# A change to a kernel

A Trainium2 kernel in raw Bass. Each change is traced through the code before it is run; then its result is given, and at the end why.

## The inputs

From the reference program:

~~~python
kernel_name = 'mk_adaln_d1_jaxref_r4_df1b01'
~~~

The reference program's inputs, by name, type and shape:

~~~text
L0_attn_x: float32 [4, 2048, 512]
L0_attn_Wqkv: float32 [1536, 512]
L0_attn_bqkv: float32 [1536]
L0_attn_Wo: float32 [512, 512]
L0_attn_bo: float32 [512]
L0_ffn_gate_weight: float32 [128, 512]
L0_ffn_gate_up_proj: float32 [48, 384, 512]
L0_ffn_down_proj: float32 [48, 512, 192]
L0_ffn_old_to_new: int32 [128]
L0_c: float32 [4, 512]
L0_wmod: float32 [512, 3072]
~~~

## The kernel

This version passes the check below. Parts that the changes do not touch are left out, as marked.

~~~python
from contextlib import ExitStack
import numpy as np
import concourse.bass as bass
from concourse import mybir
F32 = mybir.dt.float32
F32R = mybir.dt.float32r
BF16 = mybir.dt.bfloat16
I32 = mybir.dt.int32
ALU = mybir.AluOpType
ACT = mybir.ActivationFunctionType
AX = mybir.AxisListType
P = 128
NB, T, C, H, HD = 4, 2048, 512, 16, 32
KT = C // P
CH = 512
NCH = T // CH
TPC = CH // P
NT = T // P
GH = P // HD
NG = H // GH
NTOK = NB * T
NOLD, NEW, TOPK = 128, 48, 8
CAP, INTER = 192, 192
HALF = CAP // 2
# ... lines 25 to 27 left out
EPS = 1e-5
# ... lines 29 to 35 left out
K_I48, K_A16, K_B16, K_P1, K_BD, K_DUM, K_T4, K_MH = 640, 688, 704, 720, 721, 729, 745, 749
KEPT = 753
K_U, K_ONE, K_MT = KEPT, KEPT + 128, KEPT + 256
NK = 1265
ONE = 1
# ... lines 41 to 71 left out
TILES, UNITS = plan()
NTILE, NU = len(TILES), len(UNITS)
# ... lines 74 to 76 left out
NR = len(ROUNDS)
NPT, NSM, LAG = 12, 3, 3
N_JOIN = 2 * NCH - 1
NS1 = NS2 = 3
NCK = NCH * NG
# ... lines 82 to 94 left out
def front():
# ... lines 96 to 103 left out
    for i, step in enumerate(tiles(2)):
# ... lines 105 to 112 left out
    for n in range(NCK):
        j, g = divmod(n, NG)
        out += [("proj", n, 0), ("proj", n, 1), ("shuffle", n), ("mul", n, 0), ("mul", n, 1)]
        if n:
            out += [("high", n - 1), ("split", n - 1)]
        out += [("vproj", j, g)] + spread[n] + [("sum", n)]
    return out + [("high", NCK - 1), ("split", NCK - 1), ("second",)]
# ... lines 120 to 125 stand in the diff
    for i in range(LAST_CHUNK, NTILE):
        beside[(i - LAST_CHUNK) // 4].append(("max", 0, i))
    beside[4] += [("most", 0, 1), ("row", 0, 1), ("negated", 0, 1)]
    for hh in range(1, H):
        at = NU * (hh - 1) + TILES_FROM
        for i in range(NTILE):
            beside[at + i * NU // NTILE].append(("max", hh, i))
            if i in (FIRST_HALF - 1, NTILE - 1):
                half, n = int(i >= FIRST_HALF), at + i * NU // NTILE
                beside[n + 1].append(("most", hh, half))
                beside[n + 2].insert(0, ("row", hh, half))
                closing[n + 2].append(("negated", hh, half))
# ... lines 138 to 156 stand in the diff
            out.append(("score", *divmod(n, NU)))
        out += due[n]
        if n < NU * H:
            out += beside[n]
        out += closing[n]
    return out
NV, NPT_B = NR * H, 2 * NU * H
def moved(nn):
    return 16 * sum(3 if m % NCH == 0 else 4 for m in range(nn % 2, nn + 1, 2))
STEPS = front() + stream()
USES = [step for step in STEPS if step[0] in ("max", "row")]
EMPTIED = {step: n + 1 for n, step in enumerate(step for step in STEPS if step[0] in ("max", "vproj"))}
FIRST = [step for step in STEPS if step[0] in ("turn", "proj", "vproj")]
N_USE, N_ROW, N_DVE, N_FIRST, N_V = len(USES), 2 * H, len(EMPTIED), len(FIRST), NT
N_QT = N_FIRST - N_V
NFB = 5
# ... lines 173 to 189 stand in the diff
        out.append(("place", j))
    return out + [("slot", NCH - 1)]
TERMS = ((0, 0), (1, 0), (0, 1))
ROUTING = routing()
TURNED = [step for step in ROUTING if step[0] in ("turn", "back", "old", "place")]
N_TURNED = len(TURNED)
# ... lines 196 to 210 left out
def adaln_block(nc, x, wqkv, bqk, bv, wo, bo, cT, wmod, gwT, o2n_col, o2n_row, wgu, wdn, cos, sin, kst, out):
    with ExitStack() as ctx:
# ... lines 213 to 221 left out
        otd = dram("otd", [NB, NG, P, T])
# ... lines 223 to 234 left out
        K = place("consts", [P, KEPT], F32)
# ... lines 236 to 258 left out
        den = place("den", [P, T], F32)
        OT_AT = at[0]
        ot = place("ot", [P, T], F32)
# ... lines 262 to 284 left out
        o1 = place("o1", [P, T], F32)
        o2 = place("o2", [P, T], F32)
# ... lines 287 to 313 left out
        wot = place("wot", [P, KT, C], F32)
        gwt = place("gwt", [P, KT, NOLD], F32)
        rows = place("rows", [P, 2, C], F32)
        otc = place("otc", [P, 2, NG - 1, CH], F32)
        xc = place("xc", [P, 2, TPC, C], F32)
        assert at[0] <= C_END
        at[0] = PHASE
        x1 = place("x1", [P, 2, TPC, C], F32)
        xn = place("xn", [P, TPC, C], F32)
# ... lines 323 to 339 left out
        stC = place("stC", [P, TPC, 6], F32)
        mvC = place("mvC", [P, TPC, 2], F32)
        rsC = place("rsC", [P, TPC], F32)
        nmC = place("nmC", [P, TPC], F32)
# ... lines 344 to 363 left out
        PS = ctx.enter_context(nc.psum_tensor("PS", [P, 8, 512], F32))
# ... lines 365 to 399 left out
        varC_ready = sem("varC_ready")
        rsC_done = sem("rsC_done")
# ... lines 402 to 416 left out
        mt_ready = sem("mt_ready")
        mrow_in = [sem("mrow_in0"), sem("mrow_in1")]
        s2_ready = sem("s2_ready")
# ... lines 420 to 423 left out
        joined = sem("joined")
        o_moved = [sem("o_moved0"), sem("o_moved1")]
        den_inv = sem("den_inv")
        ot_ready = [sem("ot_ready%d" % j) for j in range(NCH)]
        ot_out = [sem("ot_out%d" % j) for j in range(NCH)]
        rows_in = sem("rows_in")
        y_in = [sem("y_in0"), sem("y_in1")]
        c_in = [sem("c_in0"), sem("c_in1")]
        gabo = sem("gabo")
        wo_gated = sem("wo_gated")
        xg_ready = sem("xg_ready")
        y_ps = sem("y_ps")
        y_used = sem("y_used")
        st_done = sem("st_done")
        ag_done = sem("ag_done")
        x1_out = [sem("x1_out0"), sem("x1_out1")]
        h2_out = sem("h2_out")
        u_ready = sem("u_ready")
# ... lines 442 to 447 left out
        nm_ready = sem("nm_ready")
# ... lines 449 to 451 left out
        xn_ready = sem("xn_ready")
# ... lines 453 to 488 left out
        def wait_apart(eng, sem, value):
            eng.wait_ge(sem, value if sem in (scat, *xg_in) else ONE + value)
            eng.sem_inc(passed, 1)
# ... lines 492 to 497 left out
        def _(sp):
# ... lines 499 to 509 left out
            for f in range(2):
                rows_of = slice(NTOK + f * HALF, NTOK + (f + 1) * HALF)
# ... lines 512 to 517 left out
            with sp.Fori(0, NB) as b:
# ... lines 519 to 529 left out
                def stack(hh, j, parts):
                    cols = slice(j * CH, (j + 1) * CH)
# ... lines 532 to 548 left out
                def move(hh, j):
                    nn = NCH * hh + j
                    own, cols = slice(hh % GH * HD, (hh % GH + 1) * HD), slice(j * CH, (j + 1) * CH)
                    if hh % GH == 0:
                        wait_apart(sp, ot_out[j], 16 * ((NG - 1) * b + hh // GH))
                    wait_apart(sp, o_free, NCH * H * b + nn + 1)
                    for slot_of, whole in enumerate((ot, o1, o2, den)):
                        if j or slot_of != 2:
                            sp.dma_start(whole[own, cols], od[slot_of * HD:(slot_of + 1) * HD, nn % 2]).then_inc(o_moved[nn % 2], 16)
                def max_row(hh, half):
                    wait_apart(sp, mt_ready, 2 * (H * b + hh) + half + 1)
                    sp.dma_start(QK[3 * HD:3 * HD + 1, hh % 2, 0, half * (T // 2):(half + 1) * (T // 2)].bitcast(F32),
                                 mT[:, half].bitcast(F32)).then_inc(mrow_in[half], 16)
                def output_weights():
                    sp.dma_start(wot[:, :, :], wo).then_inc(rows_in, 16)
                    sp.dma_start(gwt[:, :, :], gwT).then_inc(rows_in, 16)
                    sp.dma_start(rows[:, 0], modd[b, GA * C:(GA + 1) * C].partition_broadcast(P)).then_inc(rows_in, 16)
                    sp.dma_start(rows[:, 1], bo.partition_broadcast(P)).then_inc(rows_in, 16)
                def store_group(g, chunks):
                    for j in chunks:
# ... lines 569 to 574 stand in the diff
                        load_input(j + 2)
                    if g == 1 and 0 < j < NCH - 1:
                        wait_apart(sp, rope_mul, 2 * (NCK * b + NG * j))
# ... lines 578 to 584 left out
                for i in range(2):
                    wait_apart(sp, st_out[i], 16 * (NCK // 2) * (b + 1))
                    wait_apart(sp, v_out[i], 32 * (NCH // 2) * (b + 1))
                for hh in range(1, H + 1):
# ... lines 589 to 601 left out
                    sp.dma_start(table[bass.ds(at, P), GATE:ROW], modd[b, GB * C:(GB + 1) * C].partition_broadcast(P)).then_inc(gb_out, 16)
                    if h == 1 and hh > 1:
                        store_group(g - 1, range(1, NCH - 1))
                    move(hh - 1, 1)
                    if hh < H:
                        max_row(hh, 0)
# ... lines 608 to 645 stand in the diff
                for i in range(2):
                    wait_apart(sp, x1_out[i], 32 * (b + 1))
                wait_apart(sp, h2_out, 64 * (b + 1))
# ... lines 649 to 653 left out
            wait_apart(sp, gb_out, 16 * NB * H)
# ... lines 655 to 674 left out
        def _(pool):
# ... lines 676 to 681 left out
            last.then_inc(w_lower, 1)
            with pool.Fori(0, NB) as b:
                meet(pool, 2 * b + 1)
# ... lines 685 to 690 stand in the diff
                        j = step[1]
                        pool.wait_ge(var_ready, ONE + NCH * b + j + 1)
                        nc.gpsimd.tensor_tensor(rsA[:, :], rsA[:, :], K[:, K_MH:K_MH + TPC], ALU.pow).then_inc(rs_done, 1)
                    elif kind == "lower":
                        _, j, ct = step
# ... lines 696 to 698 left out
                    elif kind == "second":
                        for i in range(2):
                            wait_apart(pool, st_out[i], 16 * (NCK // 2) * (b + 1))
                        wait_apart(pool, valued, N_V * (b + 1))
                        wait_apart(pool, rope_mul, 2 * NCK * (b + 1))
                        nc.gpsimd.memset(QK[3 * HD:3 * HD + 1, 1, 1, :].bitcast(F32), 1.0).then_inc(ones_set, 1)
                        wait_apart(pool, ones_set, 3 * b + 3)
                    elif kind == "mul":
                        _, n, i = step
# ... lines 708 to 712 left out
                        if i == 0:
# ... lines 714 to 716 left out
                            nc.gpsimd.tensor_tensor(t1[:, n % 2], qraw[:, :, :], table_of, ALU.mult).then_inc(rope_mul, 1)
                        else:
                            pool.wait_ge(q_shuf, ONE + chunk + 1)
                            nc.gpsimd.tensor_tensor(qs[:, :, :], qs[:, :, :], table_of, ALU.mult).then_inc(rope_mul, 1)
                    elif kind == "fold":
                        pool.wait_ge(rows_in, ONE + 64 * (b + 1))
                        nc.gpsimd.tensor_tensor(rows[:, 1], rows[:, 0], rows[:, 1], ALU.mult).then_inc(gabo, 1)
# ... lines 724 to 733 stand in the diff
                        at = NR * hh + r
                        pool.wait_ge(exp_done, ONE + NPT_B * b + 2 * NU * hh + tile_at(j, ks[-1]) + 1)
                        if at >= NSM:
                            pool.wait_ge(pv_done, ONE + NV * b + at - NSM + 1)
                        of = [Pt[:, (2 * NU * hh + tile_at(j, k)) % NPT] for k in ks]
                        for i in range(1, len(ks)):
                            first, _ = extent(j, ks[i])
                            total = Sm[:, at % NSM, first:CH]
                            if i == 2:
# ... lines 743 to 772 stand in the diff
                k = u % HELD
                for f in range(2):
                    pool.indirect_dma_start(X[:, k, f, :], None, table[:, :],
                                            bass.IndirectOffsetOnAxis(ap=it[:, u, f:f + 1], axis=0)).then_inc(xg_in[k], 16)
            def serve(ee, u, follow):
                e = TURN * ee + u
                for f in range(2):
                    wait_apart(pool, z_ready, 2 * e + f + 1)
                    pool.indirect_dma_start(out[:, :], bass.IndirectOffsetOnAxis(ap=it[:, u, f:f + 1], axis=0),
                                            z[:, u % HELD, f, :], None, compute_op=ALU.add).then_inc(scat, 16)
# ... lines 783 to 791 left out
        def _(act):
            act.wait_ge(consts_in, ONE + 96)
            nc.scalar.activation(ce[:, :, :], csT[:, :, :], ACT.Exp, scale=-1.0).then_inc(silu_e, 1)
            act.wait_ge(w_in, ONE + 128)
            for k in range(KT):
                last = nc.scalar.activation(W[:, 0, k], Wraw[:, k], ACT.Copy)
# ... lines 798 to 803 stand in the diff
                    if kind == "turn":
                        _, j, ct = step
# ... lines 806 to 808 left out
                        nc.scalar.activation(hraw[:, j % 2, ct], FB[n0 % NFB], ACT.Identity,
                                             bias=modb[:, ct:ct + 1], scale=modb[:, KT + ct:KT + ct + 1]).then_inc(f_act, 1)
                        n0 += 1
                    elif kind == "upper":
                        _, j, ct = step
                        act.wait_ge(f_act, ONE + N_QT * b + taken_by(("turn", j, ct)))
                        nc.scalar.activation(hTu[:, j % 2, ct], hraw[:, j % 2, ct], ACT.Copy).then_inc(h_upper, 1)
                    elif kind == "proj":
                        _, n, i = step
                        act.wait_ge(projected, ONE + 2 * NCK * b + 2 * n + i + 1)
# ... lines 819 to 831 left out
                    elif kind == "copy":
                        _, hh, j = step
                        nn = NCH * hh + j
                        act.wait_ge(pv_done, ONE + NV * b + NR * hh + LAST_ROUND[j] + 1)
                        if nn >= 2:
                            act.wait_ge(o_moved[nn % 2], ONE + moved(NCH * H - 2 + nn % 2) * b + moved(nn - 2))
                        if nn == 0:
                            act.wait_ge(q_lo, ONE + NCK * (b + 1))
                        nc.scalar.activation(od[:, nn % 2], O[j % 2], ACT.Copy).then_inc(o_free, 1)
                    elif kind == "score":
                        _, hh, u = step
                        j, kb = UNITS[u]
                        for i in range(2):
                            t = 2 * (NU * hh + u) + i
                            first, _ = extent(j, kb + i)
                            act.wait_ge(s2_ready, ONE + NPT_B * b + t + 1)
# ... lines 848 to 863 stand in the diff
                            act.wait_ge(l_ps, ONE + ci)
                        wait_apart(act, u_ready, N_TURNED * b + n + 1)
                        nc.scalar.activation(h2T[:, ct, :], PS[:, 2 + n % 2], ACT.Identity, bias=modb[:, 2 * KT + ct:2 * KT + ct + 1],
                                             scale=modb[:, 3 * KT + ct:3 * KT + ct + 1]).then_inc(u_act, 1)
                        n += 1
                    elif kind == "back":
                        t = step[2]
                        act.wait_ge(u_ready, ONE + N_TURNED * b + n + 1)
                        if t == 0:
                            act.wait_ge(h2_out, ONE + 16 * ci)
                        nc.scalar.activation(h2[:, t, :], PS[:, 2 + n % 2], ACT.Copy).then_inc(u_act, 1)
# ... lines 875 to 880 stand in the diff
                        n += 1
                    elif kind == "gate":
# ... lines 883 to 885 left out
            def xt_copy(ee, u):
                e = TURN * ee + u
                for i in range(2):
                    act.wait_ge(xt_ps, ONE + 2 * e + i + 1)
                    nc.scalar.activation(XT[:, u % 2, i], PS[:, i, 0:2 * CAP].rearrange("p (k s) -> p k s", k=2), ACT.Copy).then_inc(xt_sb, 1)
            def exp_gate(ee, u):
# ... lines 892 to 894 left out
                nc.scalar.activation(e1[:, u % 2], gate_up_banks(u)[0], ACT.Exp, scale=-1.0).then_inc(e_ready, 1)
# ... lines 896 to 905 left out
        def _(pe):
            mm = nc.tensor.matmul
            pe.wait_ge(cs_ready, ONE + 1)
            for m in range(6):
                for k in range(KT):
                    last = mm(PS[0:NB, m], csT[:, k, :], wm[:, k, m * C:(m + 1) * C], start=k == 0, stop=k == KT - 1)
                last.then_inc(mod_ps, 1)
            pe.wait_ge(mod_done, ONE + 1)
            for i in range(4 * KT):
                m, ct = (SA, CA1, SB, CB1)[i // KT], i % KT
                last = nc.tensor.transpose(PS[:, 6, i * NB:(i + 1) * NB], mods[:, m * C + ct * P:m * C + (ct + 1) * P], K[0:NB, K_ID:K_ID + NB])
# ... lines 917 to 922 stand in the diff
                    if kind in ("max", "row"):
                        if n1 >= NS1:
                            use = USES[n1 - NS1]
                            if use[0] == "row":
                                pe.wait_ge(mt_ready, ONE + N_ROW * b + 2 * use[1] + use[2] + 1)
# ... lines 928 to 940 left out
                    if kind == "turn":
                        _, j, ct = step
# ... lines 943 to 946 left out
                    elif kind == "proj":
                        _, n, i = step
# ... lines 949 to 959 left out
                    elif kind == "vproj":
                        _, j, t = step
# ... lines 962 to 966 left out
                    elif kind == "max":
                        _, hh, i = step
# ... lines 969 to 973 left out
                    elif kind == "row":
                        _, hh, half = step
                        pe.wait_ge(max_all, ONE + 2 * (H * b + hh) + half + 1)
                        nc.tensor.transpose(s1[0:NT // 2, 0:P], mx[:, half * (NT // 2):(half + 1) * (NT // 2)], ident).then_inc(s1_ready, 1)
                    elif kind == "score":
                        _, hh, u = step
# ... lines 980 to 998 left out
                    elif kind == "value":
                        _, hh, r = step
                        j, ks = ROUNDS[r]
                        g, h, at, nn = hh // GH, hh % GH, NR * hh + r, NCH * hh + j
                        pe.wait_ge(sum_done, ONE + N_SUM * H * b + N_SUM * hh + SUMS[r])
# ... lines 1004 to 1008 left out
                        if r == FIRST_ROUND[j] and nn >= 2:
                            pe.wait_ge(o_free, ONE + NCH * H * b + nn - 1)
                        begins = r == FIRST_ROUND[j]
                        of = [Pt[:, (2 * NU * hh + tile_at(j, k)) % NPT] for k in ks]
                        firsts = [extent(j, k)[0] for k in ks]
                        for i, k in enumerate(ks):
                            mm(O[j % 2][i * HD:(i + 1) * HD, firsts[i]:CH], V[:, g % 2, k, h * HD:(h + 1) * HD], of[i][:, firsts[i]:CH],
                               start=begins, stop=r == LAST_USE[j, i])
# ... lines 1017 to 1022 stand in the diff
                    kind, j = step[:2]
                    ci = NCH * b + j
                    if kind in ("turn", "back", "old", "place"):
                        if n >= 2:
                            if TURNED[n - 2][0] == "place":
                                pe.wait_ge(u_dve, ONE + NCH * b + n - 1 - copied(n - 1))
                            else:
                                pe.wait_ge(u_act, ONE + copied(N_TURNED) * b + copied(n - 1))
# ... lines 1031 to 1047 stand in the diff
                        for t in range(TPC):
                            last = nc.tensor.transpose(bank[:, t * P:(t + 1) * P], xn[:, t, ct * P:(ct + 1) * P], ident)
                        last.then_inc(u_ready, 1)
                    elif kind == "logit":
                        pe.wait_ge(u_act, ONE + copied(N_TURNED) * b + copied(TURNED.index(("turn", j, KT - 1)) + 1))
# ... lines 1053 to 1092 left out
            def turn(ee, u):
# ... lines 1094 to 1134 left out
        def _(dve):
# ... lines 1136 to 1154 left out
            for m in range(6):
# ... lines 1156 to 1159 left out
                elif m in (GA, GB):
# ... lines 1161 to 1164 left out
                    if m == GB:
                        v.tensor_tensor(dst, dst, sgn[:, :], ALU.mult).then_inc(mod_done, 1)
                    else:
                        pre.link(v.tensor_tensor(dst, dst, sgn[:, :], ALU.mult))
                else:
                    pre.link(v.tensor_copy(dst, PS[0:NB, m]))
            dve.wait_ge(modT_ps, ONE + 1)
            pre.link(v.tensor_copy(modc[:, :, :].rearrange("p b k -> p k b"), PS[:, 6, 0:4 * KT * NB].rearrange("p (k b) -> p k b", b=NB)))
            pre.end()
            a = Chain(dve, chA, 2)
            ck, cp = Chain(dve, chK, 9), Chain(dve, chP, 7)
# ... lines 1176 to 1181 stand in the diff
                    kind = step[0]
                    if kind == "stat":
                        j = step[1]
# ... lines 1185 to 1194 left out
                        v.tensor_scalar(rsA[:, :], mvA[:, :, 1], EPS, None, ALU.add).then_inc(var_ready, 1)
# ... lines 1196 to 1201 left out
                    elif kind == "vproj":
                        _, j, t = step
# ... lines 1204 to 1224 left out
                    elif kind == "max":
                        _, hh, i = step
# ... lines 1227 to 1231 left out
                        if cc == qb // TPC:
                            v.tensor_tensor_reduce(out=s1[:, 0:w], in0=s1[:, 0:w], in1=K[:, K_NEG + CH - w:K_NEG + CH],
                                                   scale=1.0, scalar=-3e38, op0=ALU.add, op1=ALU.max,
# ... lines 1235 to 1245 left out
                    elif kind == "negated":
                        _, hh, half = step
                        dve.wait_ge(mrow_in[half], ONE + 16 * (H * b + hh))
# ... lines 1249 to 1259 stand in the diff
                    ck.begin(ci)
                    dve.wait_ge(l_ps, ONE + ci + 1)
                    ck.link(v.tensor_tensor(key[:, :, :], PS[:, 4].rearrange("p (t e) -> p t e", t=TPC),
                                           negb[:, :].unsqueeze(1).broadcast_to([P, TPC, NOLD]), ALU.add))
                    ck.link(v.reduce_max(lmx[:, :], key[:, :, :], AX.X))
                    v.tensor_tensor(key[:, :, :], key[:, :, :], lmx[:, :].unsqueeze(2).broadcast_to([P, TPC, NOLD]), ALU.subtract).then_inc(key_ready, 1)
# ... lines 1266 to 1275 left out
                    ck.link(v.tensor_tensor(ex[:, :, :], ex[:, :, :], msk[:, :, :], ALU.mult))
                    ck.link(v.reduce_sum(gs[:, :], ex[:, :, :], AX.X))
                    ck.link(v.reciprocal(gs[:, :], gs[:, :]))
                    v.tensor_tensor(ex[:, :, :], ex[:, :, :], gs[:, :].unsqueeze(2).broadcast_to([P, TPC, NOLD]), ALU.mult).then_inc(g_ready, 1)
                    ck.end()
                def renumbered(j):
# ... lines 1282 to 1287 stand in the diff
                def positions(j):
                    ci = NCH * b + j
                    n = TURNED.index(("place", j))
                    bank = PS[:, 2 + n % 2]
                    cp.begin(ci)
                    dve.wait_ge(u_ready, ONE + N_TURNED * b + n + 1)
# ... lines 1294 to 1307 left out
                    cp.link(v.tensor_tensor(B1[:, :, :, :].rearrange("p t g (e b) -> p (t g e) b", b=16),
                                           lo[:, :, :].rearrange("p t e -> p (t e)").unsqueeze(2).broadcast_to([P, TPC * NEW, 16]),
                                           K[:, K_B16:K_B16 + 16].unsqueeze(1).broadcast_to([P, TPC * NEW, 16]), ALU.is_equal))
                    v.tensor_scalar(B2[:, :, :, 0, :].rearrange("p t g c -> p (t g) c"), B1[:, :, :, :].rearrange("p t g c -> p (t g) c"), K[:, K_P1:K_P1 + 1], None, ALU.mult)
                    for t in range(TPC):
                        last = v.tensor_scalar(B2[:, t, :, 1, :], B1[:, t, :, :], tcol[:, t:t + 1], None, ALU.mult)
                    last.then_inc(ab_ready, 1)
# ... lines 1315 to 1342 stand in the diff
                    v.tensor_tensor(Racc[:, :, :].rearrange("p (b g) c -> p b (g c)", g=2), Racc[:, :, :].rearrange("p (b g) c -> p b (g c)", g=2),
                                    PS[:, 5:8], ALU.add).then_inc(r_sb, 1)
                    dve.wait_ge(r_sb, ONE + ci + 1)
                for step in ROUTING:
# ... lines 1347 to 1352 stand in the diff
                        shift(j)
                    elif kind == "gate":
# ... lines 1355 to 1442 left out
~~~

## The check

Each version is built for the chip and then run in the instruction-level simulator with its race detector on. The run must end, and the outputs must be finite and agree with the reference within bounds. A version can fail by a data race, a semaphore race, a deadlock, NaN or inf, wrong values, a read of memory that it has not written, or a refusal by the build. The simulator fills memory that was never written with NaN and refuses most reads of bytes that still belong to an earlier tile.

## Change 1, to the kernel above

~~~diff
--- before.py
+++ after.py
@@ -120,6 +120,7 @@
 FIRST_HALF = sum(qb < NT // 2 for qb, _, _ in TILES)
 LAST_CHUNK = sum(qb < NT - TPC for qb, _, _ in TILES)
 TILES_FROM = 2
+OUT_AT = (10, 11, 12, 13, 15, 17, 19, 21)
 def stream():
     closing = [[] for _ in range(NU * H + 16)]
     beside = [[] for _ in range(NU * H)]
@@ -138,19 +139,27 @@
     ends = {NU * hh + ENDS[j]: (hh, j) for hh in range(H) for j in range(NCH)}
     for n, (hh, j) in ends.items():
         closing[n + LAG].append(("copy", hh, j))
-        if hh % GH == GH - 1:
+        if hh == H - 1 and j < NCH - 1:
+            closing[n + LAG + 3] += [("join", NG - 1, j), *(("inverse", NG - 1, j, i) for i in range(TPC))]
+            closing[n + LAG + 4].append(("scale", NG - 1, j))
+        elif hh % GH == GH - 1 and hh < H - 1:
             closing[n + 7].append(("join", hh // GH, j))
             for i in range(TPC):
                 closing[n + 7 + i].append(("inverse", hh // GH, j, i))
             closing[n + 7 + TPC].append(("scale", hh // GH, j))
+    last = NU * (H - 1)
+    for i, t in enumerate(OUT_AT):
+        closing[last + t].append(("out", *divmod(i, TPC)))
+    closing[last + OUT_AT[TPC - 1] + 1].append(("moments",))
+    closing[last + NU].append(("normed",))
     due = [[] for _ in range(NU * H + 16)]
     for hh in range(H):
         for r in range(NR):
             due[NU * hh + DUE[r]].append(("value", hh, r))
             beside[min(NU * hh + DUE[r] - LAG, NU * H - 1)].append(("plus", hh, r))
     closing[NU * (H - 3)].append(("fold",))
-    closing[NU * H + 2].append(("widen", 0))
-    closing[NU * H + 6].append(("widen", 1))
+    closing[NU * (H - 2) + 2].append(("widen", 0))
+    closing[NU * (H - 2) + 10].append(("widen", 1))
     out = []
     for n in range(NU * H + 16):
         if n < NU * H:
@@ -173,17 +182,23 @@
 def taken_by(step):
     return [use for use in FIRST if use[0] != "vproj"].index(step) + 1
 def routing():
-    out = [("out", 0, t) for t in range(TPC)] + [("stat", 0), ("norm", 0)]
+    out = [("join", NG - 1, NCH - 1)]
     for j in range(NCH):
         more = j + 1 < NCH
-        if more:
+        if j and more:
             out += [("out", j + 1, 0), ("out", j + 1, 1)]
         out += [("turn", j, ct) for ct in range(KT)] + [("logit", j)]
         if j:
             out.append(("slot", j - 1))
+        else:
+            out += [("inverse", NG - 1, NCH - 1, i) for i in range(TPC)] + [("scale", NG - 1, NCH - 1), ("widen", 2)]
         out.append(("gate", j))
+        if j and more:
+            out += [("out", j + 1, 2), ("out", j + 1, 3)]
         if more:
-            out += [("out", j + 1, 2), ("out", j + 1, 3), ("stat", j + 1)]
+            out.append(("stat", j + 1))
+        if j == 0:
+            out.append(("widen", 3))
         out += [("back", j, t) for t in range(TPC)] + [("old", j, 0), ("old", j, 1), ("new", j)]
         if more:
             out.append(("norm", j + 1))
@@ -569,6 +584,16 @@
                         wait_apart(sp, ot_ready[j], NG * b + g + 1)
                         cols = slice(j * CH, (j + 1) * CH)
                         sp.dma_start(otd[b, g, :, cols], ot[:, cols]).then_inc(ot_out[j], 16)
+                def load_attention(j):
+                    wait_apart(sp, ot_out[j], 16 * (NG - 1) * (b + 1))
+                    for g in range(NG - 1):
+                        sp.dma_start(otc[:, j % 2, g], otd[b, g, :, j * CH:(j + 1) * CH]).then_inc(y_in[j % 2], 16)
+                def load_tokens(j):
+                    sp.dma_start(xc[:, j % 2], x[b, j].rearrange("(t p) c -> p t c", p=P)).then_inc(c_in[j % 2], 16)
+                def store_tokens(j):
+                    ci = NCH * b + j
+                    wait_apart(sp, y_used, TPC * (ci + 1))
+                    sp.dma_start(out[bass.ds(ci * CH, CH), :].rearrange("(t p) c -> p t c", p=P), x1[:, j % 2]).then_inc(x1_out[j % 2], 16)
                 for n in range(NCK):
                     j, g = divmod(n, NG)
                     if g == 1 and j + 2 < NCH:
@@ -608,38 +633,32 @@
                     if h == 1 and hh > 1:
                         store_group(g - 1, range(NCH - 1, NCH))
                     move(hh - 1, 2)
+                    if hh == H - 2:
+                        for j in range(2):
+                            load_attention(j)
+                            load_tokens(j)
                     if h == 1 and g + 1 < NG:
                         load_values(g + 1)
                     if h == 0 and g < NG:
                         store_group(g - 1, range(1))
+                store_tokens(0)
+                load_attention(2)
+                load_tokens(2)
                 move(H - 1, NCH - 1)
-                def load_attention(j):
-                    wait_apart(sp, ot_out[j], 16 * (NG - 1) * (b + 1))
-                    for g in range(NG - 1):
-                        sp.dma_start(otc[:, j % 2, g], otd[b, g, :, j * CH:(j + 1) * CH]).then_inc(y_in[j % 2], 16)
-                def load_tokens(j):
-                    sp.dma_start(xc[:, j % 2], x[b, j].rearrange("(t p) c -> p t c", p=P)).then_inc(c_in[j % 2], 16)
-                for j in range(2):
-                    load_attention(j)
-                    load_tokens(j)
                 meet(sp, 2 * b + 2)
-                def store_tokens(j):
-                    ci = NCH * b + j
-                    wait_apart(sp, y_used, TPC * (ci + 1))
-                    sp.dma_start(out[bass.ds(ci * CH, CH), :].rearrange("(t p) c -> p t c", p=P), x1[:, j % 2]).then_inc(x1_out[j % 2], 16)
                 def store_rows(j):
                     ci = NCH * b + j
                     wait_apart(sp, u_act, copied(N_TURNED) * b + copied(TURNED.index(("back", j, TPC - 1)) + 1))
                     sp.dma_start(table[bass.ds(ci * CH, CH), 0:C].rearrange("(t p) c -> p t c", p=P), h2[:, :, :]).then_inc(h2_out, 16)
                     wait_apart(sp, n_sb, ci + 1)
                     sp.dma_start(table[bass.ds(ci * CH, CH), C:GATE].rearrange("(t p) c -> p t c", p=P), gN[:, :, :]).then_inc(g_out, 16)
+                store_tokens(1)
+                load_attention(3)
+                load_tokens(3)
+                wait_apart(sp, ot_ready[NCH - 1], NG * (b + 1))
                 sp.dma_start(W[:, :, :, :, :].bitcast(F32), wd).then_inc(w_in, 16)
-                store_tokens(0)
                 for j in range(NCH):
-                    if j + 2 < NCH:
-                        load_attention(j + 2)
-                        load_tokens(j + 2)
-                    if j + 1 < NCH:
+                    if 0 < j < NCH - 1:
                         store_tokens(j + 1)
                     store_rows(j)
                 wait_apart(sp, w_in, 16 * (b + 1) + 128)
@@ -685,6 +704,29 @@
                 nc.gpsimd.memset(QK[3 * HD:3 * HD + 1, 0, 1, :].bitcast(F32), 1.0).then_inc(ones_set, 1)
                 wait_apart(pool, ones_set, 3 * b + 1)
                 nc.gpsimd.memset(part[:, :, :], -3e38).then_inc(ones_set, 1)
+                def widen(j):
+                    if j < 2:
+                        pool.wait_ge(gabo, ONE + b + 1)
+                        pool.wait_ge(c_in[j % 2], ONE + 32 * b + 16)
+                    else:
+                        pool.wait_ge(c_in[j % 2], ONE + 32 * (b + 1))
+                    nc.gpsimd.tensor_tensor(xc[:, j % 2], xc[:, j % 2], rows[:, 1:2].broadcast_to([P, TPC, C]), ALU.add).then_inc(xg_ready, 1)
+                def join(g, j):
+                    nn = NCH * (GH * g + GH - 1) + j
+                    cols = slice(j * CH, (j + 1) * CH)
+                    pool.wait_ge(o_moved[nn % 2], ONE + moved(NCH * H - 2 + nn % 2) * b + moved(nn))
+                    nc.gpsimd.tensor_tensor(ot[:, cols], ot[:, cols], o1[:, cols], ALU.add).then_inc(joined, 1)
+                    if j:
+                        pool.wait_ge(joined, ONE + N_JOIN * (NG * b + g) + 2 * j)
+                        nc.gpsimd.tensor_tensor(ot[:, cols], ot[:, cols], o2[:, cols], ALU.add).then_inc(joined, 1)
+                def scale(g, j):
+                    cols = slice(j * CH, (j + 1) * CH)
+                    pool.wait_ge(joined, ONE + N_JOIN * (NG * b + g) + 2 * j + 1)
+                    pool.wait_ge(den_inv, ONE + TPC * (NCK * b + NCH * g + j + 1))
+                    nc.gpsimd.tensor_tensor(ot[:, cols], ot[:, cols], den[:, cols], ALU.mult).then_inc(ot_ready[j], 1)
+                def spread_of(j):
+                    pool.wait_ge(varC_ready, ONE + NCH * b + j + 1)
+                    nc.gpsimd.tensor_tensor(rsC[:, :], rsC[:, :], K[:, K_MH:K_MH + TPC], ALU.pow).then_inc(rsC_done, 1)
                 for step in STEPS:
                     kind = step[0]
                     if kind == "stat":
@@ -724,10 +766,7 @@
                         for k in range(KT):
                             nc.gpsimd.tensor_tensor(wot[:, k], wot[:, k], rows[:, 0], ALU.mult).then_inc(wo_gated, 1)
                     elif kind == "widen":
-                        j = step[1]
-                        pool.wait_ge(gabo, ONE + b + 1)
-                        pool.wait_ge(c_in[j % 2], ONE + 32 * b + 16)
-                        nc.gpsimd.tensor_tensor(xc[:, j % 2], xc[:, j % 2], rows[:, 1:2].broadcast_to([P, TPC, C]), ALU.add).then_inc(xg_ready, 1)
+                        widen(step[1])
                     elif kind == "plus":
                         _, hh, r = step
                         j, ks = ROUNDS[r]
@@ -743,30 +782,21 @@
                                 pool.wait_ge(sum_done, ONE + N_SUM * H * b + N_SUM * hh + SUMS[r] - 1)
                             nc.gpsimd.tensor_tensor(total, of[0][:, first:CH] if i == 1 else total, of[i][:, first:CH], ALU.add).then_inc(sum_done, 1)
                     elif kind == "join":
-                        _, g, j = step
-                        nn = NCH * (GH * g + GH - 1) + j
-                        cols = slice(j * CH, (j + 1) * CH)
-                        pool.wait_ge(o_moved[nn % 2], ONE + moved(NCH * H - 2 + nn % 2) * b + moved(nn))
-                        nc.gpsimd.tensor_tensor(ot[:, cols], ot[:, cols], o1[:, cols], ALU.add).then_inc(joined, 1)
-                        if j:
-                            pool.wait_ge(joined, ONE + N_JOIN * (NG * b + g) + 2 * j)
-                            nc.gpsimd.tensor_tensor(ot[:, cols], ot[:, cols], o2[:, cols], ALU.add).then_inc(joined, 1)
+                        join(*step[1:])
                     elif kind == "scale":
-                        _, g, j = step
-                        cols = slice(j * CH, (j + 1) * CH)
-                        pool.wait_ge(joined, ONE + N_JOIN * (NG * b + g) + 2 * j + 1)
-                        pool.wait_ge(den_inv, ONE + TPC * (NCK * b + NCH * g + j + 1))
-                        nc.gpsimd.tensor_tensor(ot[:, cols], ot[:, cols], den[:, cols], ALU.mult).then_inc(ot_ready[j], 1)
+                        scale(*step[1:])
+                    elif kind == "moments":
+                        spread_of(0)
                 meet(pool, 2 * b + 2)
                 for step in ROUTING:
                     if step[0] == "stat":
-                        j = step[1]
-                        ci = NCH * b + j
-                        pool.wait_ge(varC_ready, ONE + ci + 1)
-                        nc.gpsimd.tensor_tensor(rsC[:, :], rsC[:, :], K[:, K_MH:K_MH + TPC], ALU.pow).then_inc(rsC_done, 1)
-                        if j + 2 < NCH:
-                            pool.wait_ge(c_in[j % 2], ONE + 32 * (b + 1))
-                            nc.gpsimd.tensor_tensor(xc[:, j % 2], xc[:, j % 2], rows[:, 1:2].broadcast_to([P, TPC, C]), ALU.add).then_inc(xg_ready, 1)
+                        spread_of(step[1])
+                    elif step[0] == "widen":
+                        widen(step[1])
+                    elif step[0] == "join":
+                        join(*step[1:])
+                    elif step[0] == "scale":
+                        scale(*step[1:])
             meet(pool, 2 * NB + 1)
             def gather(ee, u):
                 wait_apart(pool, it_in[u], 16 * (ee + 1))
@@ -798,6 +828,12 @@
             last.then_inc(w_upper, 1)
             with act.Fori(0, NB) as b:
                 meet(act, 2 * b + 1)
+                def norm(j):
+                    ci = NCH * b + j
+                    act.wait_ge(nm_ready, ONE + ci + 1)
+                    act.wait_ge(u_ready, ONE + N_TURNED * b + (TURNED.index(("turn", j - 1, KT - 1)) + 1 if j else 0))
+                    for t in range(TPC):
+                        nc.scalar.activation(xn[:, t, :], x1[:, j % 2, t, :], ACT.Identity, bias=nmC[:, t:t + 1], scale=rsC[:, t:t + 1]).then_inc(xn_ready, 1)
                 n0 = 0
                 for step in STEPS:
                     kind = step[0]
@@ -848,16 +884,15 @@
                             if t >= NPT:
                                 act.wait_ge(pv_done, ONE + NV * b + NR * ((t - NPT) // (2 * NU)) + ROUND_OF[(t - NPT) % (2 * NU)] + 1)
                             nc.scalar.activation(Pt[:, t % NPT, first:CH], S2[t % NS2][:, first:CH], ACT.Exp, scale=SCALE).then_inc(exp_done, 1)
+                    elif kind == "normed":
+                        norm(0)
                 meet(act, 2 * b + 2)
                 n = 0
                 for step in ROUTING:
                     kind, j = step[:2]
                     ci = NCH * b + j
                     if kind == "norm":
-                        act.wait_ge(nm_ready, ONE + ci + 1)
-                        act.wait_ge(u_ready, ONE + N_TURNED * b + (TURNED.index(("turn", j - 1, KT - 1)) + 1 if j else 0))
-                        for t in range(TPC):
-                            nc.scalar.activation(xn[:, t, :], x1[:, j % 2, t, :], ACT.Identity, bias=nmC[:, t:t + 1], scale=rsC[:, t:t + 1]).then_inc(xn_ready, 1)
+                        norm(j)
                     elif kind == "turn":
                         ct = step[2]
                         if ct == 0:
@@ -875,6 +910,8 @@
                         n += 1
                     elif kind == "old":
                         act.wait_ge(u_ready, ONE + N_TURNED * b + n + 1)
+                        if j == 0:
+                            act.wait_ge(ot_ready[NCH - 1], ONE + NG * (b + 1))
                         nc.scalar.activation((gT, mTb)[step[2]][:, :, :], PS[:, 2 + n % 2].rearrange("p (c q) -> p c q", c=TPC), ACT.Copy).then_inc(u_act, 1)
                         n += 1
                     elif kind == "place":
@@ -917,6 +954,18 @@
             last.then_inc(modT_ps, 1)
             with pe.Fori(0, NB) as b:
                 meet(pe, 2 * b + 1)
+                def rows_out(j, t):
+                    if j == 0 and t == 0:
+                        pe.wait_ge(wo_gated, ONE + KT * (b + 1))
+                        pe.wait_ge(mt_ready, ONE + N_ROW * (b + 1))
+                    if t == 0:
+                        pe.wait_ge(y_in[j % 2], ONE + 48 * (2 * b + j // 2 + 1))
+                        pe.wait_ge(ot_ready[j], ONE + NG * (b + 1))
+                    pe.wait_ge(y_used, ONE + TPC * NCH * b + max(TPC * j + t - 1, 0))
+                    for k in range(KT):
+                        rows_of = otc[:, j % 2, k, t * P:(t + 1) * P] if k < NG - 1 else ot[:, j * CH + t * P:j * CH + (t + 1) * P]
+                        last = mm(PS[:, t % 2], rows_of, wot[:, k, :], start=k == 0, stop=k == KT - 1)
+                    last.then_inc(y_ps, 1)
                 n0, n1 = 0, 0
                 for step in STEPS:
                     kind = step[0]
@@ -1017,6 +1066,8 @@
                         if firsts[1] > firsts[0]:
                             mm(O[j % 2][3 * HD:P, firsts[0]:firsts[1]], onesv[:, :], of[0][:, firsts[0]:firsts[1]], start=begins, stop=False)
                         mm(O[j % 2][3 * HD:P, firsts[1]:CH], onesv[:, :], Sm[:, at % NSM, firsts[1]:CH], start=begins, stop=r == LAST_ROUND[j]).then_inc(pv_done, 1)
+                    elif kind == "out":
+                        rows_out(*step[1:])
                 meet(pe, 2 * b + 2)
                 n = 0
                 for step in ROUTING:
@@ -1031,17 +1082,7 @@
                         bank = PS[:, 2 + n % 2]
                         n += 1
                     if kind == "out":
-                        t = step[2]
-                        if j == 0 and t == 0:
-                            pe.wait_ge(wo_gated, ONE + KT * (b + 1))
-                        if t == 0:
-                            pe.wait_ge(y_in[j % 2], ONE + 48 * (2 * b + j // 2 + 1))
-                            pe.wait_ge(ot_ready[j], ONE + NG * (b + 1))
-                        pe.wait_ge(y_used, ONE + TPC * NCH * b + max(TPC * j + t - 1, 0))
-                        for k in range(KT):
-                            rows_of = otc[:, j % 2, k, t * P:(t + 1) * P] if k < NG - 1 else ot[:, j * CH + t * P:j * CH + (t + 1) * P]
-                            last = mm(PS[:, t % 2], rows_of, wot[:, k, :], start=k == 0, stop=k == KT - 1)
-                        last.then_inc(y_ps, 1)
+                        rows_out(j, step[2])
                     elif kind == "turn":
                         ct = step[2]
                         pe.wait_ge(xn_ready, ONE + TPC * (ci + 1))
@@ -1176,6 +1217,35 @@
             with dve.Fori(0, NB) as b:
                 meet(dve, 2 * b + 1)
                 v.tensor_copy(modb[:, :], modc[:, b, :]).then_inc(modb_set, 1)
+                def residual(j, t):
+                    ci = NCH * b + j
+                    if j == 0 and t == 0:
+                        dve.wait_ge(s2_ready, ONE + NPT_B * b + 2 * NU * (H - 1))
+                    if t == 0:
+                        dve.wait_ge(xg_ready, ONE + ci + 1)
+                        dve.wait_ge(x1_out[j % 2], ONE + 32 * b + 16 * (j // 2))
+                    dve.wait_ge(y_ps, ONE + TPC * ci + t + 1)
+                    v.tensor_tensor(x1[:, j % 2, t, :], PS[:, t % 2], xc[:, j % 2, t, :], ALU.add).then_inc(y_used, 1)
+                    wait_apart(dve, y_used, TPC * ci + t + 1)
+                    v.bn_stats(stC[:, t, :], x1[:, j % 2, t, :]).then_inc(st_done, 1)
+                def moments(j):
+                    ci = NCH * b + j
+                    wait_apart(dve, st_done, TPC * (ci + 1))
+                    for t in range(TPC):
+                        last = v.bn_aggr(mvC[:, t, :], stC[:, t, :])
+                    last.then_inc(ag_done, 1)
+                    dve.wait_ge(ag_done, ONE + ci + 1)
+                    dve.wait_ge(xn_ready, ONE + TPC * ci)
+                    v.tensor_scalar(rsC[:, :], mvC[:, :, 1], EPS, None, ALU.add).then_inc(varC_ready, 1)
+                def shift(j):
+                    ci = NCH * b + j
+                    dve.wait_ge(rsC_done, ONE + ci + 1)
+                    v.scalar_tensor_tensor(nmC[:, :], mvC[:, :, 0], -1.0, rsC[:, :], ALU.mult, ALU.mult).then_inc(nm_ready, 1)
+                def inverse(g, j, i):
+                    cols = slice(j * CH + i * P, j * CH + (i + 1) * P)
+                    nn = NCH * (GH * g + GH - 1) + j
+                    dve.wait_ge(o_moved[nn % 2], ONE + moved(NCH * H - 2 + nn % 2) * b + moved(nn))
+                    v.reciprocal(den[:, cols], den[:, cols]).then_inc(den_inv, 1)
                 swap = list(range(HD // 2, HD)) + list(range(HD // 2))
                 n0, n1 = 0, 0
                 for step in STEPS:
@@ -1249,11 +1319,12 @@
                         dve.wait_ge(s1_ready, ONE + N_USE * b + row_at + 1)
                         v.tensor_scalar(mT[:, half], S1[row_at % NS1][0:NT // 2, 0:P], -1.0, None, ALU.mult).then_inc(mt_ready, 1)
                     elif kind == "inverse":
-                        _, g, j, i = step
-                        cols = slice(j * CH + i * P, j * CH + (i + 1) * P)
-                        nn = NCH * (GH * g + GH - 1) + j
-                        dve.wait_ge(o_moved[nn % 2], ONE + moved(NCH * H - 2 + nn % 2) * b + moved(nn))
-                        v.reciprocal(den[:, cols], den[:, cols]).then_inc(den_inv, 1)
+                        inverse(*step[1:])
+                    elif kind == "out":
+                        residual(*step[1:])
+                    elif kind == "moments":
+                        moments(0)
+                        shift(0)
                 meet(dve, 2 * b + 2)
                 def gates(j):
                     ci = NCH * b + j
@@ -1282,6 +1353,8 @@
                     ci = NCH * b + j
                     dve.wait_ge(n_ps, ONE + ci + 1)
                     dve.wait_ge(g_out, ONE + 16 * ci)
+                    if j == 0:
+                        dve.wait_ge(ot_ready[NCH - 1], ONE + NG * (b + 1))
                     pn = PS[:, 4, 0:TPC * 96].rearrange("p (t v e) -> p t v e", t=TPC, v=2)
                     v.tensor_copy(gN[:, :, :], pn[:, :, 0, :])
                     v.tensor_copy(mN[:, :, :], pn[:, :, 1, :]).then_inc(n_sb, 1)
@@ -1315,28 +1388,6 @@
                     dve.wait_ge(ab_ready, ONE + ci + 1)
                     cp.link(v.tensor_scalar(tcol[:, :], tcol[:, :], float(TPC), None, ALU.add))
                     cp.end()
-                def residual(j, t):
-                    ci = NCH * b + j
-                    if t == 0:
-                        dve.wait_ge(xg_ready, ONE + ci + 1)
-                        dve.wait_ge(x1_out[j % 2], ONE + 32 * b + 16 * (j // 2))
-                    dve.wait_ge(y_ps, ONE + TPC * ci + t + 1)
-                    v.tensor_tensor(x1[:, j % 2, t, :], PS[:, t % 2], xc[:, j % 2, t, :], ALU.add).then_inc(y_used, 1)
-                    wait_apart(dve, y_used, TPC * ci + t + 1)
-                    v.bn_stats(stC[:, t, :], x1[:, j % 2, t, :]).then_inc(st_done, 1)
-                def moments(j):
-                    ci = NCH * b + j
-                    wait_apart(dve, st_done, TPC * (ci + 1))
-                    for t in range(TPC):
-                        last = v.bn_aggr(mvC[:, t, :], stC[:, t, :])
-                    last.then_inc(ag_done, 1)
-                    dve.wait_ge(ag_done, ONE + ci + 1)
-                    dve.wait_ge(xn_ready, ONE + TPC * ci)
-                    v.tensor_scalar(rsC[:, :], mvC[:, :, 1], EPS, None, ALU.add).then_inc(varC_ready, 1)
-                def shift(j):
-                    ci = NCH * b + j
-                    dve.wait_ge(rsC_done, ONE + ci + 1)
-                    v.scalar_tensor_tensor(nmC[:, :], mvC[:, :, 0], -1.0, rsC[:, :], ALU.mult, ALU.mult).then_inc(nm_ready, 1)
                 def collect(j):
                     ci = NCH * b + j
                     dve.wait_ge(r_ps, ONE + ci + 1)
@@ -1347,6 +1398,8 @@
                     kind, j = step[:2]
                     if kind == "out":
                         residual(j, step[2])
+                    elif kind == "inverse":
+                        inverse(*step[1:])
                     elif kind == "stat":
                         moments(j)
                     elif kind == "norm":
~~~

### Trace

1. Hunks in order.
- `OUT_AT`: eight positions in the last head.
- `stream()`: head 15 gets early `join`/`inverse`/`scale` for j=0..2, then `out` for chunks 0 and 1, `moments`, `normed`. `widen` 0 and 1 move to head 14.
- `routing()`: starts with `join(3,3)`, drops `out`/`stat`/`norm` of chunk 0 and `out` of chunk 1, adds `inverse`, `scale`, `widen` 2 and 3.
- SP: `load_attention`/`load_tokens` 0 and 1 at hh=14; `store_tokens(0)` and loads of chunk 2 before `move(15,3)`; chunk 1 store and chunk 3 loads after `meet`; new `ot_ready[3]` wait before the W load.
- Pool, ACT, PE, DVE: bodies become functions called from both lists. New guards: `mt_ready` on PE, `s2_ready` on DVE, `ot_ready[3]` before `gT`/`mTb` and `gN`/`mN`.

2. Positions. Chunk j has 4(j+1) key blocks taken in pairs, so NU = 2+4+6+8 = 20, and `ENDS` in chunk order would be 1, 5, 11, 19 (its defining line is left out). With last = 300: chunk 0 copies at 304, joins at 307, scales at 308; chunk 1 copies at 308, joins at 311, scales at 312; chunk 2 joins at 317, scales at 318. The `out` steps stand at 310..313 and 315, 317, 319, 321. `closing` has 336 entries, so 321 is in bounds. `moments` is at 314 and `normed` at 320.

3. Does PE's first early `out` block something it depends on? It waits `ot_ready[0] >= NG*(b+1)`, from Pool `scale(3,0)` at 308, which needs `o_moved[0]` at moved(60) and `den_inv`. SP `move(15,0)` needs only `o_free` 61, from ACT's copy at 304, whose value matmuls PE issued earlier. No cycle. Chunk 1 at 315 needs the scale at 312, also earlier.

4. SP order: `move(15,2)` needs `o_free` 63, the ACT copy at 314. `store_tokens(0)` needs `y_used` 4, the DVE residual at 313. `move(15,3)` then needs the copy at 322. PE reaches 322 by passing `out(1,0)` to `out(1,3)`, which wait `y_used` up to 6 and `y_in[1]` loaded at hh=14; neither needs SP's later work. `store_tokens(1)` follows `meet`, and no engine needs it before meeting. Closed.

5. Does early `widen(0)` at 282 stall Pool against SP? It waits `c_in[0] >= 32b+16`. SP issues that after `move(13,2)`, which needs the copy near 274, and after `ot_out[j] >= 48(b+1)`. Group 2 is stored at hh=12 (chunk 0) and hh=13 (chunks 1 to 3). Pool's `plus` for those rounds precedes 282. The hh=14 work printed before it, such as `max_row(14,0)`, needs `mt_ready` produced within head 13. `gabo` comes from `fold` at 260. Closed.

6. Moments: at 314 DVE increments `varC_ready`, Pool's `spread_of(0)` raises it to a power, DVE's `shift(0)` waits `rsC_done`. Pool at 314 has only earlier plus/join/scale work, fed by PE and ACT. ACT's `norm(0)` at 320 needs `nm_ready`, fed from 314. `moments(1)` waits `xn_ready >= TPC*(4b+1)` before rewriting `rsC`, and `norm(0)` increments four times before `meet`. Good.

7. Counts. `joined` before chunk 3's second add: 1+2+2+1 = 6 = 2*3; scale waits 7 = `N_JOIN`. `den_inv` still runs in chunk order. `y_in[0]` for chunk 0 is 48(2b+1), and chunk 2's loads start only after `y_used` 4, so they cannot fill that wait. `c_in` likewise: 32b+16, then 32(b+1). `xg_ready` order is 0, 1, 2, 3. `x1_out[0]` for chunk 2 is 32b+16 from `store_tokens(0)`; chunk 3 uses `store_tokens(1)`. All four chunks are stored once: 0, 1, then `0 < j < NCH-1` gives 2 and 3, so 32(b+1) is reached.

8. `out` accumulates in `PS[:, t % 2]`, banks 0 and 1, while scoring still runs. Is another user live there? The `mt_ready >= N_ROW*(b+1)` wait covers all 32 row negations. Each row's transpose waits `max_all`, and VectorE is a strict FIFO, as the Trainium skill's TensorE page says, so every S1 reader is finished. That S2 and O avoid banks 0 and 1 is in unseen lines; 3+3+2 = 8 banks fits S1 lowest. Reuse within `out` waits `y_used >= 4j+t-1`, the residual of t-2. Closed on printed waits.

9. `x1` starts at `PHASE` and takes 2*4*512*4 = 16384 bytes. One parity slot of `QK` (q and k, T=2048, fp32) is also 16384 bytes. The guard `s2_ready >= NPT_B*b + 2*NU*15` proves all scores of head 14 read; head 15 uses slot 1. `xn` (8192 bytes) would fall in slot 1; `norm(0)` runs on ACT after it has waited `s2_ready` for every score of head 15. This fits if QK is placed at `PHASE`, a line left out. `stC`, `mvC`, `rsC`, `nmC` are now written during head 15; the placements before them are left out, so what they overlay cannot be settled.

10. Does removing chunk 3's join from before `meet` expose live bytes? `move(15,3)` may still read `od` and write `ot`, `o1`, `o2`, `den` after `meet`. W, `gT`/`mTb` and `gN`/`mN` have `ot_ready[3]` waits, and that semaphore follows all four moves. `h2T`, `h2` and the gate temporaries have none; their addresses are left out. No printed line shows an overlap.

11. Input buffers: `xc`/`otc` are filled at hh=14, during attention. They follow `wot` and `rows`, filled before `fold`, in the same region below `C_END`, which suggests space dead after the front. Refills of slot 0 wait `y_used` 4; slot 1 waits 8. Race closed on visible reads.

12. Routing dispatch: `kind, j = step[:2]` gives j=3 (the group) for join, scale and inverse, but those branches pass `*step[1:]`, and no bank counter moves for them. Pool's j=0 order is join, scale, widen 2, stat 1, widen 3, none needing a later Pool step. `TURNED` is unchanged, so bank parity holds. The moved functions are all defined before their first call. Operand shapes and engines are unchanged.

13. Weighing: no cycle, miscount or printed overlap was found. The riskiest new access is the residual write into `x1` while head 15 is scored, closed by the `s2_ready` wait. The remaining risk is a race on bytes whose placement is left out (`stC`, `od` against `h2T`). Forecast: the version should pass.

Verdict before the run: it passes the check (chance of passing: 73 in 100).

### Result

The version passed the check. It also gave the right result on a Trainium2 chip.

## Why change 1 passed

A near version failed with a data race:

~~~text
RaceCondition: Single-core race (core 0)
READ(stC_127) without proper synchronization with prior op WRITE(stC_127) which is DVE instruction #1172, but this READ is only synchronized with DVE instructions through #1171.
Prior Instruction I-25435 : DVE BNStats out=[dt.float32@stC_127_set:[[24, 128], [1, 6]]] in=[dt.float32@x1_110_set+2048:[[4096, 128], [1, 512]]]  update:S[st_done]++1
Current Instruction I-25440 : DVE BNStatsAggregate out=[dt.float32@mvC_128_set:[[8, 128], [1, 2]]] in=[dt.float32@stC_127_set:[[24, 128], [1, 6]]] 
~~~

From that version to this one:

~~~diff
--- before.py
+++ after.py
@@ -151,5 +151,5 @@
     for i, t in enumerate(OUT_AT):
         closing[last + t].append(("out", *divmod(i, TPC)))
-    closing[last + OUT_AT[TPC]].append(("moments",))
+    closing[last + OUT_AT[TPC - 1] + 1].append(("moments",))
     closing[last + NU].append(("normed",))
     due = [[] for _ in range(NU * H + 16)]
~~~

`stC` is `[P, TPC, 6]`: one set of four slots, shared by every chunk. The statistics of chunk 0 must therefore be aggregated before `residual(1, 0)` writes slot 0 again. `OUT_AT` puts `out(0, 3)` at 13 and `out(1, 0)` at 15. This version puts `moments` at `OUT_AT[TPC - 1] + 1` = 14, so DVE issues it between them.

In `moments(0)`, `wait_apart(dve, st_done, TPC * (ci + 1))` then covers exactly the four `bn_stats` of chunk 0. The `ag_done` wait finishes the reads before the next `bn_stats` is issued.

The near version used `OUT_AT[TPC]` = 15. The loop had already appended `out(1, 0)` there, so a fifth `bn_stats` came first while the wait still asked for four. The message shows it: the writer's input is `x1_110_set+2048`, and 2048 = TPC * C is the start of chunk 1's half of `x1`. The `BNStatsAggregate` reading `stC_127` is synchronized only through #1171, one short of #1172.

The deciding rule comes from the code and the message: a wait for four increments does not cover a fifth writer. Had the count been raised, the aggregate would have mixed one slot of chunk 1 into chunk 0 (not run).

The trace in hindsight. The forecast was right. The nearest deciding points are step 2, "`moments` is at 314", with `out(1,0)` at 315, and step 6, which follows `varC_ready`, `rsC_done` and `xn_ready`. Neither asks who next writes `stC`, the hazard that the near version's run exposed. Step 13 holds `stC` only for its unseen placement.

No step's conclusion is false, but step 6's "fed by PE and ACT" is incomplete: `join` also waits `o_moved` from SP and `scale` waits `den_inv` from DVE, both issued before 314. Recounted: 307/308, 311/312, 317/318 for join and scale, `joined` 6 and 7, and 16384 bytes for `x1`, which the 4096-element row in the message confirms.

Steps 2 (`ENDS`), 8 (bank layout), 9 (address of `QK`), 10 and 11 rest on left-out lines. The pass shows that the checker found no conflict there. Step 10 leaves out that DVE runs `inverse(3, 3, i)`, with its `o_moved` wait, before its gate work.

To carry over. When one chunk's steps are moved among another's, list each single-buffered scratch tile (here `stC`) and check that its reader is issued, with a count covering exactly its own writers, and waited for (here by the `ag_done` wait) before the next chunk's first write.
